# A change to a kernel

A Trainium2 kernel in raw Bass. Each change is traced through the code before it is run; then its result is given, and at the end why.

## The inputs

From the reference program:

~~~python
kernel_name = 'mk_recurrent_d4_jaxref_r8_a13bc9'
~~~

The reference program's inputs, by name, type and shape:

~~~text
L0_attn_x: float32 [4, 1024, 128]
L0_attn_fwd_in_proj_w: float32 [548, 128]
L0_attn_fwd_conv_w: float32 [288, 1, 4]
L0_attn_fwd_conv_b: float32 [288]
L0_attn_fwd_dt_bias: float32 [4]
L0_attn_fwd_A_log: float32 [4]
L0_attn_fwd_Dp: float32 [4]
L0_attn_fwd_norm_w: float32 [256]
L0_attn_fwd_out_proj_w: float32 [128, 256]
L0_attn_bwd_in_proj_w: float32 [548, 128]
L0_attn_bwd_conv_w: float32 [288, 1, 4]
L0_attn_bwd_conv_b: float32 [288]
L0_attn_bwd_dt_bias: float32 [4]
L0_attn_bwd_A_log: float32 [4]
L0_attn_bwd_Dp: float32 [4]
L0_attn_bwd_norm_w: float32 [256]
L0_attn_bwd_out_proj_w: float32 [128, 256]
L0_attn_layer_out_proj_w: float32 [128, 256]
L0_attn_layer_scale: float32 [128]
L0_ffn_w_fc: float32 [512, 128]
L0_ffn_b_fc: float32 [512]
L0_ffn_w_proj: float32 [128, 512]
L0_ffn_b_proj: float32 [128]
L1_attn_w_in: float32 [128, 384]
L1_attn_b_in: float32 [384]
L1_attn_w_out: float32 [128, 128]
L1_attn_b_out: float32 [128]
L1_ffn_W1: float32 [512, 128]
L1_ffn_b1: float32 [512]
L1_ffn_W2: float32 [128, 512]
L1_ffn_b2: float32 [128]
L1_ffn_scale: float32 []
L2_attn_Wqkv: float32 [128, 384]
L2_attn_bqkv: float32 [384]
L2_attn_Wproj: float32 [128, 128]
L2_attn_bproj: float32 [128]
L2_ffn_router_w: float32 [32, 128]
L2_ffn_router_bias: float32 [32]
L2_ffn_gate_w: float32 [32, 128, 128]
L2_ffn_up_w: float32 [32, 128, 128]
L2_ffn_down_w: float32 [32, 128, 128]
L2_ffn_sgate_w: float32 [512, 128]
L2_ffn_sup_w: float32 [512, 128]
L2_ffn_sdown_w: float32 [128, 512]
L3_attn_Wq: float32 [128, 128]
L3_attn_bq: float32 [128]
L3_attn_Wk: float32 [128, 128]
L3_attn_bk: float32 [128]
L3_attn_Wv: float32 [128, 128]
L3_attn_bv: float32 [128]
L3_attn_Wo: float32 [128, 128]
L3_attn_bo: float32 [128]
L3_ffn_W1: float32 [8, 128, 512]
L3_ffn_b1: float32 [8, 512]
L3_ffn_W2: float32 [8, 512, 128]
L3_ffn_b2: float32 [8, 128]
L3_ffn_Wr: float32 [128, 8]
L3_ffn_br: float32 [8]
~~~

## The kernel

This version passes the check below. Parts that the changes do not touch are left out, as marked.

~~~python
from contextlib import ExitStack, contextmanager
from dataclasses import dataclass
import math
import numpy as np
import concourse.bass as bass
from concourse import mybir
F32 = mybir.dt.float32
BF16 = mybir.dt.bfloat16
U32 = mybir.dt.uint32
I32 = mybir.dt.int32
ALU = mybir.AluOpType
ACT = mybir.ActivationFunctionType
# ... lines 13 to 16 left out
NT = T // P
HALF = 512
# ... lines 19 to 43 left out
E2, TOPK, SHARED = 32, 4, 4
E3 = 8
CH = HID // P
TILES2 = E2 + TOPK * BATCH * T // P
TILES3 = E3 + BATCH * T // P
TOK_TILES = BATCH * NT
# ... lines 50 to 74 left out
def build_program(nc, a, out, ctx):
# ... lines 76 to 80 left out
    def sem(name):
        s = sem_scope[0].enter_context(nc.semaphore(name))
        sems.append(s)
        return s
# ... lines 85 to 138 left out
    x2_rows, y2_rows, x3_rows, y3_rows = (
        nc.dram_tensor(name, (tiles * P, width), F32, kind="Internal").ap()
        for name, tiles, width in (("x2_rows", TILES2, D), ("y2_rows", TILES2, D), ("x3_rows", TILES3, D + 1),
# ... lines 142 to 146 left out
    def mamba_layer(seqs):
        n_ = "l0_"
# ... lines 149 to 152 left out
        NA = 2
# ... lines 154 to 237 left out
        with ExitStack() as c:
# ... lines 239 to 288 left out
            slots = [ps(c, f"{n_}job{i}", [P, 2, HALF]) for i in range(NA)]
# ... lines 290 to 300 left out
            (ring_made, ring_v, ring_a, zeroed, tapped, silued, link_s, gs, mm_s, st_s, ym, yg_s, sq_s, fin_s, sum_s, std_s, final_s,
             bw_s, xdt_s, cd_s, wlast_s) = (
                sem(n_ + k) for k in ("ring_made", "ring_v", "ring_a", "zeroed", "tapped", "silued", "link", "gs", "mm_s", "st_s", "ym",
                                      "yg_s", "sq_s", "fin_s", "sum_s", "std_s", "final_s", "bw_s", "xdt_s", "cd_s", "wlast_s"))
            b_moved = [sem(f"{n_}b_moved{i}") for i in range(2)]
            b_zeroed, bias_zeroed = sem(n_ + "b_zeroed"), sem(n_ + "bias_zeroed")
            ln_sum, ln_centre, ln_square, ln_var, ln_std, ln_rstd, ln_norm = (
                sem(n_ + k) for k in ("ln_sum", "ln_centre", "ln_square", "ln_var", "ln_std", "ln_rstd", "ln_norm"))
            ts_abs, ts_exped, ts_wed, ts_logged, ts_dted, ts_decay, ts_cutted, da_s = (
                sem(n_ + k) for k in ("ts_abs", "ts_exped", "ts_wed", "ts_logged", "ts_dted", "ts_decay", "ts_cutted", "da_s"))
            q_filled, q_tmp, q_done, hm_s, h_round, hq_s, s_gated, updated = (
                sem(n_ + k) for k in ("q_filled", "q_tmp", "q_done", "hm_s", "h_round", "hq_s", "s_gated", "updated"))
            first_x, in_ident, in_alog, in_bias, in_quant, in_dt, in_conv, in_sel, in_z, in_comb, in_rest, taps_in = (
                sem(n_ + k) for k in ("first_x", "in_ident", "in_alog", "in_bias", "in_quant", "in_dt", "in_conv", "in_sel", "in_z", "in_comb",
                                      "in_rest", "taps_in"))
            consts_s, alog_s, bias_s, b_cols, w_rounded = (
                sem(n_ + k) for k in ("consts_s", "alog_s", "bias_s", "b_cols", "w_rounded"))
            ids_set = sem(n_ + "ids_set")
# ... lines 319 to 327 left out
            def slot_of(e):
                return slots[ring_at[e] % NA]
# ... lines 330 to 340 left out
            with nc.Block() as block:
# ... lines 342 to 384 left out
                def _(pe):
                    pe.wait_ge(zeroed, 4)
                    for e in order:
                        kind = e[0]
                        if kind in ring_kinds:
# ... lines 390 to 392 left out
                            slot = slots[r % NA]
# ... lines 394 to 678 left out
                def _(dve):
                    link = linker(dve, link_s)
                    dve.wait_ge(zeroed, 4)
                    for e in dve_order:
# ... lines 683 to 738 left out
                        elif kind == "conv":
# ... lines 740 to 742 left out
                            for back in range(1, TAPS):
                                ins = dve.scalar_tensor_tensor(to[:, back:], flat(e)[:, 0:T - back],
                                                               W["cw_xc"][:, u % 2, k, TAPS - 1 - back:TAPS - back], to[:, back:],
                                                               ALU.mult, ALU.add)
                                if back + 1 < TAPS:
# ... lines 748 to 998 left out
    def attention_layers(seqs, first_loads, second_loads, x_slots, experts, shares):
# ... lines 1000 to 1007 left out
        NP_, NR = 3, 3
# ... lines 1009 to 1026 left out
        ahead = max_events(0)
        unit_end = []
        for u in range(len(units)):
            later = max_events(u + 1) if u + 1 < len(units) else []
            ahead += later[:BEHIND] + [("turn_max", *units[u])]
            unit_end.append(len(ahead))
            ahead += later[BEHIND:]
# ... lines 1034 to 1036 left out
        due[STEPS * NGB] = len(ahead)
# ... lines 1038 to 1097 left out
        for k in range(TOPK):
# ... lines 1099 to 1101 left out
        spread([("place", b, k, t) for b in range(BATCH) for k in range(TOPK) for t in range(NT)],
# ... lines 1103 to 1107 left out
        for G in range(NGB):
            for s, (ch, j) in enumerate(key_steps):
                for pair in range(2):
# ... lines 1111 to 1115 left out
                    order += ahead[done:goal]
# ... lines 1117 to 1148 left out
        with ExitStack() as c:
# ... lines 1150 to 1170 left out
            idx = sb(c, n + "idx", [P, TOPK, N])
# ... lines 1172 to 1198 left out
            w_loaded, w2_loaded, ones_set, acc_clear, qk_stored, m_stored = (
                sem(n + k) for k in ("w_loaded", "w2_loaded", "ones_set", "acc_clear", "qk_stored", "m_stored"))
            qk_loaded = [sem(f"{n}qk_loaded{i}") for i in range(NQ)]
            pads_set = sem(n + "pads_set")
            m_loaded = [sem(f"{n}m_loaded{i}") for i in range(2)]
            ring_made, ring_v, ring_a, m_ready, st_made, exped, pv_done, o_evac, step, astep = (
                sem(n + k) for k in ("ring_made", "ring_v", "ring_a", "m_ready", "st_made", "exped", "pv_done", "o_evac",
                                     "step", "astep"))
            cut0, rest0, cut1, rest1 = (sem(n + k) for k in ("cut0", "rest0", "cut1", "rest1"))
            ln_sum, ln_centre, ln_square, ln_var, ln_std, ln_rstd, ln_norm = (
                sem(n + k) for k in ("ln_sum", "ln_centre", "ln_square", "ln_var", "ln_std", "ln_rstd", "ln_norm"))
            rows_loaded, even_s, gate_s, updated = (
                sem(n + k) for k in ("rows_loaded", "even_s", "gate_s", "updated"))
            base_in, above_s, base_made, base_s, base_stored = (
                sem(n + k) for k in ("base_in", "above_s", "base_made", "base_s", "base_stored"))
            summed, m_first, m_second, m_padded = (sem(n + k) for k in ("summed", "m_first", "m_second", "m_padded"))
            r_exped, topped, taken_s, counted, hot_s, slot_s, slots_set, chosen_s, experts_in = (
                sem(n + k) for k in ("r_exped", "topped", "taken_s", "counted", "hot_s", "slot_s", "slots_set",
# ... lines 1217 to 1233 left out
            with nc.Block() as block:
                @block.sync
                def _(sp):
# ... lines 1237 to 1245 left out
                    for e in order:
# ... lines 1247 to 1259 left out
                        elif kind == "load":
                            G = e[1]
# ... lines 1262 to 1300 left out
                def _(pool):
# ... lines 1302 to 1360 left out
                    for b in range(BATCH):
                        pool.wait_ge(placed[b], 16 * TOPK * NT)
                @block.tensor
                def _(pe):
# ... lines 1365 to 1369 left out
                    for e in order:
# ... lines 1371 to 1428 left out
                        elif kind == "values":
                            _, G, ch, j = e
                            k_at = at[e]
                            v, chunk = G // NG, 2 * G + ch
                            pe.wait_ge(exped, 2 * (k_at + 1))
# ... lines 1434 to 1440 left out
                            for h in range(GH):
                                ins = pe.matmul(acc[h * SLOT:h * SLOT + DH + 1, lo:HALF], v_aug[:, v % 2, j, G % NG * GH + h],
                                                prob[:, k_at % NP_, h, lo:HALF], start=j == 0, stop=j == 4 * ch + 3,
# ... lines 1444 to 1543 left out
                        elif kind in ("total", "earlier"):
                            half = e[1]
                            slot = ring(e)
                            pe.wait_ge(taken_s, TOPK * BATCH)
# ... lines 1548 to 1551 left out
                def _(act):
                    for e in order:
# ... lines 1554 to 1557 left out
                        if kind == "scores":
                            _, G, ch, j, pair = e
                            s = at[e]
                            k_at = at[("values", G, ch, j)]
                            act.wait_ge(st_made, s + 1)
                            if (k_at, pair) == (2, 0):
                                act.wait_ge(base_stored, 16)
                            if pair == 0 and k_at >= NP_:
                                act.wait_ge(pv_done, k_at - NP_ + 1)
                            lo = span(ch, j)
                            act.activation(prob[:, k_at % NP_, 2 * pair:2 * pair + 2, lo:HALF], sring[s % 2][:, :, lo:HALF],
# ... lines 1569 to 1646 left out
                def _(dve):
# ... lines 1648 to 1650 left out
                    for e in order:
# ... lines 1652 to 1681 left out
                        elif kind == "turn_out":
# ... lines 1683 to 1688 left out
                            elif g == 0 and v >= BATCH + 2:
                                dve.wait_ge(placed[v - BATCH - 2], 16 * TOPK * NT)
# ... lines 1691 to 1760 left out
                        elif kind == "r_top":
# ... lines 1762 to 1773 left out
                            dve.tensor_scalar(idx[:, :, mine].rearrange("p k t -> p t k"), at8[:, :, 0:TOPK], -1.0, float(E2), ALU.mult, ALU.add
                                              ).then_inc(topped, 1)
                            link(dve.tensor_reduce(r_sum, best8[:, :, 0:TOPK], X, ALU.add))
                            link(dve.tensor_scalar(r_sum, r_sum, 1e-12, None, ALU.max))
                            link(dve.reciprocal(r_sum, r_sum))
                            link(dve.tensor_tensor(shares[:, :, mine].rearrange("p k t -> p t k"), best8[:, :, 0:TOPK], bcast(r_sum, TOPK), ALU.mult))
# ... lines 1780 to 1805 left out
                        elif kind == "r_taken":
# ... lines 1807 to 1811 left out
                            for k in range(TOPK):
# ... lines 1813 to 1815 left out
                                else:
                                    dve.wait_ge(taken_s, TOPK * b + k)
                                    link(dve.tensor_tensor(hit, rank_b([P, NT, E2]), here, ALU.is_equal))
                                    dve.tensor_tensor(by_tile, by_tile, hit, ALU.add).then_inc(taken_s, 1)
                            dve.wait_ge(taken_s, TOPK * (b + 1))
# ... lines 1821 to 1823 left out
                        elif kind == "r_slot":
# ... lines 1825 to 1828 left out
                            if k == TOPK - 1:
# ... lines 1830 to 1835 left out
    def place(pool, q, rows, slots):
        for k in range(slots.shape[1]):
            for t in range(NT):
                at = q.b * NT + t
                pool.indirect_dma_start(rows, bass.IndirectOffsetOnAxis(slots[:, k, at:at + 1], 0), q.rows[:, t], None,
                                        bounds_check=rows.shape[0] - 1).then_inc(placed[q.b], 16)
    def fetch(pool, dst, rows, slots, t, arrived):
        pool.indirect_dma_start(dst, None, rows, bass.IndirectOffsetOnAxis(slots[:, t:t + 1], 0),
                                bounds_check=rows.shape[0] - 1).then_inc(arrived, 16)
    def routed_tiles(experts, x_rows, y_rows, weights, loads):
# ... lines 1846 to 1854 left out
        with ExitStack() as c:
# ... lines 1856 to 1865 left out
            held_loaded = [sem(f"{n}held_loaded{k}") for k in range(len(bounds) - 1)]
            x_loaded = [sem(f"{n}x_loaded{i}") for i in range(2)]
            w_kept, turned, x_kept, up_made, sg_ready, h_ready, dn_made, y_out, loaded = (
                sem(n + k) for k in ("w_kept", "turned", "x_kept", "up_made", "sg_ready", "h_ready", "dn_made", "y_out", "loaded"))
# ... lines 1870 to 1885 left out
            with nc.Block() as block:
# ... lines 1887 to 1957 left out
                def _(act):
                    def load(it, half):
                        act.dma_start(xs[:, half], half_tiles(x_view, it, half)).then_inc(x_loaded[half], 16)
                    def keep(it, q, ahead):
# ... lines 1962 to 1965 left out
                        if ahead and 2 * (q + 1) % hb == 0:
                            load(it + 1, 2 * q // hb)
                    def steps(it, ahead=True):
                        keep(it, 0, ahead)
                        for k in range(body):
                            s = it * body + k
                            if k % 2 == 0 and k // 2 + 1 < pairs:
                                keep(it, k // 2 + 1, ahead)
# ... lines 1974 to 1981 left out
                    steps(iters - 1, ahead=False)
# ... lines 1983 to 2009 left out
    def switch_tiles(experts, x_rows, y_rows, held):
# ... lines 2011 to 2016 left out
        with ExitStack() as c:
# ... lines 2018 to 2026 left out
            x_loaded = [sem(f"{n}x_loaded{i}") for i in range(2)]
            w_kept, turned, x_kept, up_made, h_ready, dn_made, y_out, ids_kept = (
                sem(n + k) for k in ("w_kept", "turned", "x_kept", "up_made", "h_ready", "dn_made", "y_out", "ids_kept"))
# ... lines 2030 to 2131 left out
                        dve.wait_ge(dn_made, at + 2)
                        made_y = psd[p2 % 2][:, 0:2 * D].rearrange("p (k d) -> p k d", k=2)
                        r = at % room_w
                        dve.tensor_tensor(y[:, half, at % hb:at % hb + 2], made_y, w[:, r:r + 2, width - D:width], ALU.add).then_inc(y_out, 1)
                    for s in range(room_w):
                        keep_weights(s)
                    keep_ids(0)
                    for p2 in range(n_tiles // 2):
                        at = 2 * p2
                        if at % hb == 0 and at + hb < n_tiles:
                            keep_ids(at // hb + 1)
                        keep(p2)
                        for s in range(at + room_w, min(at + room_w + 2, n_tiles)):
                            keep_weights(s)
    def between_layers(seqs2, seqs3, slots, shares, hot, taken):
        n_ = "b_"
        NR, NB = 3, 5
        PER = NT // 4
        timed = []
        def put(pos, *events):
            timed.extend((pos, e) for e in events)
        for b in range(BATCH):
            for i in range(2 * SHARED):
                put(b - 0.47 + 0.08 * i, ("sh", b, i // 2, i % 2))
            for q, (summed_at, gate_at) in enumerate(((0.42, 0.515), (0.64, 0.655), (0.88, 0.895), (1.13, 1.145))):
                put(b + 0.19 + 0.04 * q, ("so", b, q))
                put(b + 0.25 * q, ("gather", b, q))
                put(b + summed_at, ("comb", b, q))
                put(b + gate_at, ("gate", b, q))
                put(b + gate_at + 0.01, ("upd", b, q))
            for at_, e in ((1.17, "ln_sum"), (1.18, "ln_centre"), (1.20, "ln_square"), (1.22, "ln_var"), (1.24, "ln_std"),
                           (1.26, "ln_norm"), (1.29, "ln_turn"), (1.31, "logits"), (1.315, "r_exp"), (1.32, "r_hot")):
                put(b + at_, (e, b))
            if b + 1 < BATCH:
                for tp in range(NT // 2):
                    put(b + 1.34 + 0.05 * tp, ("qkv", b, tp))
                put(b + 1.57, ("kv", b))
                put(b + 1.65, ("q_turn", b))
                put(b + 1.73, ("y", b, 0))
                put(b + 1.81, ("y", b, 1))
                put(b + 1.89, ("out_turn", b))
                put(b + 1.97, ("out_proj", b))
        order = [e for _, e in sorted(timed, key=lambda v: v[0])]
        ring_kinds = ("sh", "so", "ln_turn", "qkv", "q_turn", "y", "out_turn", "out_proj")
        by_dve = {"sh", "y"}
        ring_order = [e for e in order if e[0] in ring_kinds]
        ring_at = {e: i for i, e in enumerate(ring_order)}
        order_of = {"sh": [e for e in order if e[0] == "sh"]}
        at, seen = {}, {}
        for e in order:
            at[e] = seen.get(e[0], 0)
            seen[e[0]] = at[e] + 1
        with ExitStack() as c:
            back = sb(c, n_ + "back", [P, NB, TOPK, PER, D])
            sg = sb(c, n_ + "sg", [P, 2, HALF])
            h = sb(c, n_ + "h", [P, SHARED, T])
            acc = sb(c, n_ + "acc", [P, 2, NT, D])
            gate = sb(c, n_ + "gate", [P, NT, D])
            prod = sb(c, n_ + "prod", [P, PER, D])
            sq = sb(c, n_ + "sq", [P, NT, D])
            ln = sb(c, n_ + "ln", [P, 5, NT])
            qk = sb(c, n_ + "qk", [P, NT, 2 * D])
            top = sb(c, n_ + "top", [P, NT, 2 * NH])
            v = sb(c, n_ + "v", [P, NT, D + 1])
            qT = sb(c, n_ + "qT", [P, T])
            kv = sb(c, n_ + "kv", [P, D + NH])
            den = sb(c, n_ + "den", [P, NT, NH])
            att = sb(c, n_ + "att", [P, NT, D])
            attT = sb(c, n_ + "attT", [P, T])
            slots_ps = [ps(c, f"{n_}job{i}", [P, 2, HALF]) for i in range(NR)]
            pskv = ps(c, n_ + "pskv", [P, D + 1])
            psl = ps(c, n_ + "psl", [P, BATCH, NT, E3])
            pr = sb(c, n_ + "pr", [P, NT, E3])
            eq = sb(c, n_ + "eq", [P, NT, E3])
            best = sb(c, n_ + "best", [P, NT])
            token = sb(c, n_ + "token", [P, 3, BATCH, NT])
            total, nmean, ss, sd, rstd = (ln[:, i] for i in range(5))
            (ring_made, ring_v, ring_a, sg_s, summed, gate_s, prod_s, updated, link_s, qk_sub, exped, kv_made, kv_s, ones_s) = (
                sem(n_ + k) for k in ("ring_made", "ring_v", "ring_a", "sg_s", "summed", "gate_s", "prod_s", "updated", "link",
                                      "qk_sub", "exped", "kv_made", "kv_s", "ones_s"))
# ... lines 2212 to 2218 stand in the diff
                by[who] += 1
                freed.append((ring_v if who == "v" else ring_a, by[who]))
            def freed_of(*e):
                return freed[ring_at[e]]
            def made(*e):
                return ring_made, ring_at[e] + 1
            def slot_of(e):
                return slots_ps[ring_at[e] % NR]
            def flat(e):
                return slot_of(e)[:].rearrange("p a b -> p (a b)")
            def tiles_of(q):
                return slice(q * PER, (q + 1) * PER)
            with nc.Block() as block:
                @block.sync
                def _(sp):
                    sp.wait_ge(ids_filled, 16)
                @block.gpsimd
                def _(pool):
                    pool.memset(v[:, :, D:D + 1], 1.0).then_inc(ones_s, 1)
                    for e in order:
# ... lines 2239 to 2251 stand in the diff
                    for e in order:
                        kind, b = e[0], e[1]
                        if kind in ring_kinds:
                            r = ring_at[e]
                            if r >= NR:
                                pe.wait_ge(*freed[r - NR])
                            slot = slots_ps[r % NR]
                        if kind == "sh":
                            _, _, m, half = e
                            for u in range(2):
                                ins = pe.matmul(slot[:, u], shared_w[:, m, u * D:(u + 1) * D], seqs2[b].cols(half), start=True, stop=True)
                            ins.then_inc(ring_made, 1)
                        elif kind == "so":
                            pe.wait_ge(*freed_of("sh", b, SHARED - 1, 1))
                            for j in range(PER):
                                t, to = e[2] * PER + j, slot[:, 0, j * P:(j + 1) * P]
                                for m in range(SHARED):
                                    ins = pe.matmul(to, h[:, m, t * P:(t + 1) * P], shared_w[:, m, 2 * D:3 * D],
                                                    start=m == 0, stop=m == SHARED - 1)
                            ins.then_inc(ring_made, 1)
                        elif kind == "ln_turn":
                            pe.wait_ge(ln_norm, b + 1)
                            for t in range(NT):
                                ins = pe.transpose(slot[:, t // 4, t % 4 * P:(t % 4 + 1) * P], seqs3[b].xn[:, t], ident[:])
                            ins.then_inc(ring_made, 1)
                        elif kind == "logits":
                            pe.matmul(psl[:, b], ones_sq[:], B["l3_rbias"].unsqueeze(1).to_broadcast([P, NT, E3]), start=True, stop=False)
                            pe.wait_ge(*freed_of("ln_turn", b))
                            for t in range(NT):
                                ins = pe.matmul(psl[:, b, t], tile_cols(seqs3[b].xT, t), W["l3_router"][:], start=False, stop=t == NT - 1)
                            ins.then_inc(logits_made, 1)
                        elif kind == "qkv":
                            pe.wait_ge(*freed_of("ln_turn", b))
                            for k in range(2):
                                pe.matmul(slot[:, k, 0:3 * D], tile_cols(seqs3[b].xT, 2 * e[2] + k), wqkv[:], start=True, stop=False)
                                ins = pe.matmul(slot[:, k, 0:3 * D], ones_sq[:], B["l3_bqkv"], start=False, stop=True)
                            ins.then_inc(ring_made, 1)
                        elif kind == "kv":
                            pe.wait_ge(ones_s, 1)
                            pe.wait_ge(exped, NT // 2 * (b + 1))
                            pe.wait_ge(*freed_of("qkv", b, NT // 2 - 1))
                            if b:
                                pe.wait_ge(kv_s, b)
                            for t in range(NT):
                                ins = pe.matmul(pskv[:], qk[:, t, D:2 * D], v[:, t], start=t == 0, stop=t == NT - 1)
                            ins.then_inc(kv_made, 1)
                        elif kind == "q_turn":
                            for t in range(NT):
                                ins = pe.transpose(slot[:, t // 4, t % 4 * P:(t % 4 + 1) * P], qk[:, t, 0:D], ident[:])
                            ins.then_inc(ring_made, 1)
                        elif kind == "y":
                            pe.wait_ge(kv_s, b + 1)
                            pe.wait_ge(*freed_of("q_turn", b))
                            for k in range(4):
                                t = 4 * e[2] + k
                                ins = pe.matmul(slot[:, k // 2, k % 2 * 256:k % 2 * 256 + D + NH], qT[:, t * P:(t + 1) * P], kv[:],
                                                start=True, stop=True)
                            ins.then_inc(ring_made, 1)
                        elif kind == "out_turn":
                            pe.wait_ge(*freed_of("y", b, 1))
                            for t in range(NT):
                                ins = pe.transpose(slot[:, t // 4, t % 4 * P:(t % 4 + 1) * P], att[:, t], ident[:])
                            ins.then_inc(ring_made, 1)
                        elif kind == "out_proj":
                            pe.wait_ge(*freed_of("out_turn", b))
                            for half in range(2):
                                pe.matmul(slot[:, half].rearrange("p (t d) -> p t d", d=D), ones_sq[:],
                                          B["l3_bo"].unsqueeze(1).to_broadcast([P, NT // 2, D]), start=True, stop=False)
                                for t in range(4 * half, 4 * half + 4):
                                    ins = pe.matmul(slot[:, half, t % 4 * P:(t % 4 + 1) * P], tile_cols(attT, t), wo[:],
                                                    start=False, stop=t % 4 == 3)
                            ins.then_inc(ring_made, 1)
                @block.scalar
                def _(act):
                    for e in order:
                        kind, b = e[0], e[1]
                        if kind in ring_kinds and kind not in ("y", "qkv"):
                            act.wait_ge(*made(*e))
                        if kind == "sh":
                            i = at[e]
                            if i >= 2:
                                act.wait_ge(*freed[ring_at[order_of["sh"][i - 2]]])
                            act.activation(sg[:, i % 2], slot_of(e)[:, 0], ACT.Silu).then_inc(sg_s, 1)
                        elif kind == "so":
                            if b >= 2:
                                act.wait_ge(gate_s, 4 * (b - 1))
                            act.copy(acc[:, b % 2, tiles_of(e[2])].rearrange("p t d -> p (t d)"), slot_of(e)[:, 0, 0:PER * D]).then_inc(ring_a, 1)
                        elif kind == "gate":
                            act.wait_ge(summed, at[e] + 1)
                            if b:
                                act.wait_ge(prod_s, 4 * (b - 1) + e[2] + 1)
                            act.activation(gate[:, tiles_of(e[2])], acc[:, b % 2, tiles_of(e[2])], ACT.Silu).then_inc(gate_s, 1)
                        elif kind == "ln_square":
                            act.wait_ge(ln_centre, b + 1)
                            act.activation(sq[:], seqs3[b].xn, ACT.Square).then_inc(ln_square, 1)
                        elif kind == "ln_std":
                            act.wait_ge(ln_var, b + 1)
                            act.activation(sd, ss, ACT.Sqrt, scale=1.0 / D, bias=eps_col[:, 0:1]).then_inc(ln_std, 1)
                        elif kind == "ln_turn":
                            act.copy(seqs3[b].xT, flat(e)).then_inc(ring_a, 1)
                        elif kind == "r_exp":
                            act.wait_ge(r_shifted, b + 1)
                            act.activation(pr[:], pr[:], ACT.Exp).then_inc(r_exped, 1)
                        elif kind == "qkv":
                            ts = slice(2 * e[2], 2 * e[2] + 2)
                            act.wait_ge(qk_sub, at[e] + 1)
                            if b:
                                act.wait_ge(kv_made, b)
                            act.copy(v[:, ts, 0:D], slot_of(e)[:, :, 2 * D:3 * D]).then_inc(ring_a, 1)
                            act.activation(qk[:, ts], qk[:, ts], ACT.Exp).then_inc(exped, 1)
                        elif kind == "q_turn":
                            if b:
                                act.wait_ge(*made("y", b - 1, 1))
                            act.copy(qT[:], flat(e)).then_inc(ring_a, 1)
                        elif kind == "out_turn":
                            if b:
                                act.wait_ge(*made("out_proj", b - 1))
                            act.copy(attT[:], flat(e)).then_inc(ring_a, 1)
                        elif kind == "out_proj":
                            act.copy(seqs3[b].s_att.rearrange("p t d -> p (t d)"), flat(e)).then_inc(ring_a, 1)
                @block.vector
                def _(dve):
                    link = linker(dve, link_s)
                    dve.memset(token[:, 0], 1.0)
                    link(dve.memset(token[:, 1], float(P)))
                    flat_token = token[:].rearrange("p k b t -> p k (b t)")
                    link(dve.tensor_tensor_scan(flat_token[:, 2], flat_token[:, 0], flat_token[:, 1], -float(P), ALU.mult, ALU.add))
                    for q in seqs3:
                        dve.tensor_scalar(q.rows[:, :, D], token[:, 2, q.b], partition[:], None, ALU.add)
                    for e in order:
                        kind, b = e[0], e[1]
                        if kind == "sh":
                            _, _, m, half = e
                            if b:
                                dve.wait_ge(*made("so", b - 1, 3))
                            dve.wait_ge(sg_s, at[e] + 1)
                            dve.tensor_tensor(h[:, m, half * HALF:(half + 1) * HALF], sg[:, at[e] % 2], slot_of(e)[:, 1], ALU.mult
                                              ).then_inc(ring_v, 1)
                        elif kind == "comb":
# ... lines 2391 to 2397 stand in the diff
                                    ins = dve.scalar_tensor_tensor(acc[:, b % 2, t], back[:, i % NB, k, j], shares[:, k, b * NT + t:b * NT + t + 1],
                                                                   acc[:, b % 2, t], ALU.mult, ALU.add)
                                if k + 1 < TOPK:
                                    link(ins)
                                else:
                                    ins.then_inc(summed, 1)
                        elif kind == "upd":
                            ts = tiles_of(e[2])
                            dve.wait_ge(gate_s, at[e] + 1)
                            if at[e]:
                                dve.wait_ge(updated, at[e])
                            dve.tensor_tensor(prod[:], seqs2[b].s_att[:, ts], gate[:, ts], ALU.mult).then_inc(prod_s, 1)
                            dve.wait_ge(prod_s, at[e] + 1)
                            dve.tensor_tensor(seqs2[b].x[:, ts], seqs2[b].x[:, ts], prod[:], ALU.add).then_inc(updated, 1)
                        elif kind == "ln_sum":
                            dve.wait_ge(updated, 4 * (b + 1))
                            if b:
                                dve.wait_ge(ln_norm, b)
                            link(dve.tensor_reduce(total, seqs3[b].x, X, ALU.add))
                            dve.tensor_scalar(nmean, total, -1.0 / D, None, ALU.mult).then_inc(ln_sum, 1)
                        elif kind == "ln_centre":
                            dve.wait_ge(ln_sum, b + 1)
                            dve.tensor_tensor(seqs3[b].xn, seqs3[b].x, bcast(nmean, D), ALU.add).then_inc(ln_centre, 1)
                        elif kind == "ln_var":
                            dve.wait_ge(ln_square, b + 1)
                            dve.tensor_reduce(ss, sq[:], X, ALU.add).then_inc(ln_var, 1)
                        elif kind == "ln_norm":
                            dve.wait_ge(ln_std, b + 1)
                            link(dve.reciprocal(rstd, sd))
                            dve.wait_ge(ln_centre, b + 1)
                            dve.tensor_tensor(seqs3[b].xn, seqs3[b].xn, bcast(rstd, D), ALU.mult).then_inc(ln_norm, 1)
                        elif kind == "logits":
                            dve.wait_ge(logits_made, b + 1)
                            link(dve.tensor_reduce(best[:], psl[:, b], X, ALU.max))
                            dve.tensor_tensor(pr[:], psl[:, b], bcast(best[:], E3), ALU.subtract).then_inc(r_shifted, 1)
                        elif kind == "r_hot":
                            mine = slice(b * NT, (b + 1) * NT)
                            rank = W["rank8"][:].unsqueeze(1).to_broadcast([P, NT, E3])
                            dve.wait_ge(r_exped, b + 1)
                            link(dve.tensor_reduce(best[:], pr[:], X, ALU.add))
                            link(dve.reciprocal(best[:], best[:]))
                            link(dve.tensor_tensor(pr[:], pr[:], bcast(best[:], E3), ALU.mult))
                            link(dve.tensor_reduce(best[:], pr[:], X, ALU.max))
                            link(dve.tensor_tensor(eq[:], pr[:], bcast(best[:], E3), ALU.is_equal))
                            link(dve.tensor_tensor(eq[:], eq[:], rank, ALU.mult))
                            link(dve.tensor_reduce(best[:], eq[:], X, ALU.max))
                            link(dve.tensor_tensor(hot[:, mine], rank, bcast(best[:], E3), ALU.is_equal))
                            link(dve.tensor_copy(taken[:, :, mine].rearrange("p e t -> p t e"), hot[:, mine]))
                        elif kind == "qkv":
                            ts = slice(2 * e[2], 2 * e[2] + 2)
                            dve.wait_ge(*made(*e))
                            if b:
                                dve.wait_ge(*made("q_turn", b - 1))
                            src = slot_of(e)[:, :, 0:2 * D].rearrange("p k (h e) -> p k h e", e=DH)
                            link(dve.tensor_reduce(top[:, ts], src, X, ALU.max))
                            dve.tensor_tensor(qk[:, ts].rearrange("p k (h e) -> p k h e", e=DH), src, bcast(top[:, ts], DH), ALU.subtract
                                              ).then_inc(qk_sub, 1)
                        elif kind == "kv":
                            dve.wait_ge(kv_made, b + 1)
                            if b:
                                dve.wait_ge(*made("y", b - 1, 1))
                            dve.tensor_tensor(kv[:, 0:D], pskv[:, 0:D], W["head_mask"][:], ALU.mult)
                            dve.tensor_scalar(kv[:, D:], W["head_ones"][:], pskv[:, D:D + 1], None, ALU.mult).then_inc(kv_s, 1)
                        elif kind == "y":
                            ts = slice(4 * e[2], 4 * e[2] + 4)
                            dve.wait_ge(*made(*e))
                            y = slot_of(e)[:].rearrange("p a (b c) -> p (a b) c", b=2)
                            link(dve.tensor_scalar(den[:, ts], y[:, :, D:D + NH], 1e-6, None, ALU.add))
                            link(dve.reciprocal(den[:, ts], den[:, ts]))
                            if b:
                                dve.wait_ge(*made("out_turn", b - 1))
                            dve.tensor_tensor(att[:, ts].rearrange("p t (h e) -> p t h e", e=DH),
                                              y[:, :, 0:D].rearrange("p t (h e) -> p t h e", e=DH), bcast(den[:, ts], DH), ALU.mult
                                              ).then_inc(ring_v, 1)
    def linear_attention(q, seqs, hot, taken, slots, experts, held, weights, bases):
        n, xT = f"a3{q.b}_", q.xT
        n_tiles, N = experts.shape[-1], TOK_TILES
        with ExitStack() as c:
            att = sb(c, n + "att", [P, NT, D])
            attT = sb(c, n + "attT", [P, T])
# ... lines 2478 to 2487 left out
            made, freed, v_out, exped, kv_s, kvb_s, turned, kept, y_s, y_out, step, ones_s, out_turned, out_kept, out_made = (
                sem(n + s) for s in ("made", "freed", "v_out", "exped", "kv_s", "kvb_s", "turned", "kept",
                                     "y_s", "y_out", "step", "ones_s", "out_turned", "out_kept", "out_made"))
            within = sb(c, n + "within", [P, E3, N])
            before = sb(c, n + "before", [P, E3, N])
# ... lines 2493 to 2498 left out
            held_loaded, masked, counted, slots_set = (sem(n + k) for k in ("held_loaded", "masked", "counted", "slots_set"))
            with nc.Block() as block:
# ... lines 2501 to 2508 left out
                def _(pool):
# ... lines 2510 to 2513 left out
                    for s in seqs:
                        place(pool, s, x3_rows, slots)
# ... lines 2516 to 2557 left out
                def _(dve):
# ... lines 2559 to 2576 left out
                    dve.tensor_copy(slots[:], slot_f[:]).then_inc(slots_set, 1)
# ... lines 2578 to 2613 left out
    def finish(seqs, y_rows, out):
        n, halves = "f_", 2 * len(seqs)
        HT = NT // 2
        with ExitStack() as c:
# ... lines 2618 to 2621 left out
            y_loaded = [sem(f"{n}y_loaded{i}") for i in range(halves)]
            gate_s, prod_s, updated, stored, warm_s = (sem(n + k) for k in ("gate_s", "prod_s", "updated", "stored", "warm_s"))
# ... lines 2624 to 2660 left out
    with ExitStack() as c:
        xn_all, xnT_all, att2 = sb(c, "l2_xn", [P, BATCH, NT, D]), sb(c, "l2_xnT", [P, BATCH, T]), sb(c, "l2_att", [P, 2, NT, D])
        slots, shares = sb(c, "l2_slots", [P, TOPK, TOK_TILES], U32), sb(c, "l2_shares", [P, TOPK, TOK_TILES])
# ... lines 2664 to 2666 left out
        with ExitStack() as c2:
# ... lines 2668 to 2670 left out
            with layer():
                attention_layers(seqs1 + seqs, first, second, slots, experts, shares)
        loads = weights(c, [("l2_shared", [P, SHARED, 3 * D]), ("l3_wqkv", [P, 3 * D]), ("l3_wo", [P, D]), ("head_mask", [P, D]),
                            ("head_ones", [P, NH]), ("l3_router", [P, E3]), ("rank8", [P, E3]), ("tile_ids", [1, TILES2])])
        with layer():
            routed_tiles(experts, x2_rows, y2_rows, a["l2_experts"], loads)
# ... lines 2677 to 2680 left out
        with layer():
            between_layers(seqs, seqs3, slots, shares, hot3, taken3)
# ... lines 2683 to 2710 left out
    for _ in range(PARTS):
# ... lines 2712 to 2805 left out
~~~

## The check

Each version is built for the chip and then run in the instruction-level simulator with its race detector on. The run must end, and the outputs must be finite and agree with the reference within bounds. A version can fail by a data race, a semaphore race, a deadlock, NaN or inf, wrong values, a read of memory that it has not written, or a refusal by the build. The simulator fills memory that was never written with NaN and refuses most reads of bytes that still belong to an earlier tile. The race detector takes semaphore waits and drains, with what follows from them, as order. Queue order serves between TensorE's matmuls and transposes, except in the row-tile case below; on another engine it does not order a compute instruction's write after an earlier compute instruction's read, whatever the distance. It also counts as data races, when nothing orders them, two engines on one PSUM bank and 32-partition quadrant, reads included; two matmuls from different row tiles of one tiling mode into one bank and quadrant; and two Pool instructions in which different Q7 cores both read or both write the same 16 partitions, the cores being counted from each operand's start partition. A wait on an engine's compute instruction covers its earlier compute instructions. Most reads of SBUF or PSUM bytes last written under another tensor's name are refused, padding included.

## Change 1, to the kernel above

~~~diff
--- before.py
+++ after.py
@@ -2212,7 +2212,7 @@
             logits_made, r_shifted, r_exped = (sem(n_ + k) for k in ("logits_made", "r_shifted", "r_exped"))
             ln_sum, ln_centre, ln_square, ln_var, ln_std, ln_norm = (
                 sem(n_ + k) for k in ("ln_sum", "ln_centre", "ln_square", "ln_var", "ln_std", "ln_norm"))
-            back_s = [sem(f"{n_}back{i}") for i in range(NB)]
+            back_s = [[sem(f"{n_}back{t}_{i}") for i in range(NB)] for t in range(PER)]
             freed, by = [], {"a": 0, "v": 0}
             for e in ring_order:
                 who = "v" if e[0] in by_dve else "a"
@@ -2239,13 +2239,14 @@
                         if e[0] == "gather":
                             _, b, q = e
                             k_at = at[e]
-                            if k_at:
-                                pool.wait_ge(back_s[(k_at - 1) % NB], 16 * PER * TOPK * ((k_at - 1) // NB + 1))
                             if k_at >= NB:
                                 pool.wait_ge(summed, k_at - NB + 1)
                             for t in range(PER):
+                                if k_at:
+                                    pool.wait_ge(back_s[t][(k_at - 1) % NB], 16 * TOPK * ((k_at - 1) // NB + 1))
                                 for k in range(TOPK):
-                                    fetch(pool, back[:, k_at % NB, k, t], y2_rows, slots[:, k], b * NT + q * PER + t, back_s[k_at % NB])
+                                    fetch(pool, back[:, k_at % NB, k, t], y2_rows, slots[:, k], b * NT + q * PER + t,
+                                          back_s[t][k_at % NB])
                 @block.tensor
                 def _(pe):
                     shared_w, wqkv, wo = W["l2_shared"], W["l3_wqkv"], W["l3_wo"]
@@ -2391,7 +2392,8 @@
                             _, _, q = e
                             i = at[e]
                             dve.wait_ge(*freed_of("so", b, q))
-                            dve.wait_ge(back_s[i % NB], 16 * PER * TOPK * (i // NB + 1))
+                            for t in range(PER):
+                                dve.wait_ge(back_s[t][i % NB], 16 * TOPK * (i // NB + 1))
                             for k in range(TOPK):
                                 for j in range(PER):
                                     t = q * PER + j
~~~

### Trace

1. The hunks, in order.
 - Hunk 1: `back_s` changes from a list of NB = 5 semaphores to PER lists of NB, named `b_back{t}_{i}`.
 - Hunk 2, Pool "gather": the wait on the previous gather moves inside the tile loop and becomes per tile, with target `16 * TOPK * (...)`. The `summed` wait now comes first. `fetch` signals `back_s[t][k_at % NB]`.
 - Hunk 3, DVE "comb": one wait becomes PER waits, on `back_s[t][i % NB]`.
 - No tensor, PSUM bank, shape or address changes.

2. Sizes. The transposes fill `slot[:, t // 4, t % 4 * P:...]` of a [P, 2, 512] slot over NT tiles, and the flat slot is copied to `xT`, so NT = 8 and `PER = NT // 4` = 2. TOPK = 4. One gather is 2 × 4 = 8 fetches. The old target was 16·2·4 = 128 per round; each new semaphore gets 4 × 16 = 64 per round, and `16 * TOPK` = 64. The counts agree.

3. Are the names and the index order right? `back_s[t][i]` is outer PER, inner NB; uses are `back_s[t][(k_at - 1) % NB]`, `back_s[t][k_at % NB]` and `back_s[t][i % NB]`, with t in 0..1 and the second index in 0..4. Names run from `b_back0_0` to `b_back1_4`, all distinct. No other use of `back_s` is printed in this layer, and its body is complete. Semaphores grow by 5, from 28 created here to 33, against the 256 on the core, of which some are reserved. The body of `layer()` is left out; `sem` enters `sem_scope[0]`, and `mamba_layer` alone names over 60, so this layer is not the large one.

4. Pool trips by hand.
 - k_at = 0: no waits; 4 fetches on [0][0], 4 on [1][0].
 - k_at = 1: t = 0 waits [0][0] ≥ 64, issues 4 on [0][1]; t = 1 waits [1][0] ≥ 64, issues 4 on [1][1].
 - k_at = 5: waits `summed` ≥ 1, then [0][4] ≥ 64, issues on [0][0], which goes from 64 to 128; likewise t = 1.
 - k_at = 6: waits `summed` ≥ 2 and [0][0] ≥ 16·4·(5//5+1) = 128. Correct.
 - The last, k_at = 4·BATCH − 1, follows the same formula; its completion is awaited by its comb.

5. Can more descriptors be outstanding now? The old code held at most one gather, 8 fetches. Now, at t = 0 of gather k, gather k−1 may have its t = 1 fetches pending (4), plus 4 new: 8. At t = 1, gather k−1's t = 1 has been awaited, leaving 4 of t = 0 plus 4 new: 8. Gather k−2 was fully awaited during k−1. The peak stays 8, so the carveout that the Trainium skill's hang page warns about sees no larger load.

6. Can different increments meet one wait? The DMA page warns that two in-flight DMAs sharing a semaphore may fill each other's count. Four fetches share [t][s], but every wait takes the full 64 of a round. The next round on [t][s] is gather k+5, behind `pool.wait_ge(summed, k_at - NB + 1)`, that is, `summed` ≥ k+1. That increment comes from comb k, after DVE waited on both [0][s] and [1][s]. Pool's own wait for round k sits in gather k+1, earlier in its queue than gather k+5. Closed by the `summed` line.

7. Does overlap between gathers k−1 and k touch shared bytes? Destinations are `back[:, k_at % NB, k, t]`, so neighbouring gathers use different slots modulo 5, and within one gather (k, t) differ. `y2_rows` and `slots` are only read. Two fetches therefore write disjoint bytes.

8. Is a slot refilled while comb still reads it? For k_at = 5, slot 0 was read by comb 0. Comb order follows gather order: positions b+0.42, 0.64, 0.88, 1.13, then 1.42 for the next b. `ins.then_inc(summed, 1)` is on the last read, and a wait on it covers earlier DVE instructions. The `summed` wait still precedes the whole tile loop, so both tiles are guarded.

9. Does DVE read before the data lands? Comb i waits [0][i % 5] and [1][i % 5] at 64·(i//5+1): comb 0 at 64, comb 5 at 128. Both are awaited. The loop variable `t` is overwritten later by `t = q * PER + j`, after its last use as a semaphore index.

10. Can the reordered Pool waits lock? Gather k needs comb k−5, which needs gather k−5 and `freed_of("so", ...)`; neither depends on gather k. Gather k−1's fetches are already issued when Pool waits on `summed`, so they finish unaided. No cycle appears.

11. Weighing. No fault was found. The riskiest new access is gather k's t = 0 writes while gather k−1's t = 1 is still in flight; the distinct `k_at % NB` slots and separate semaphores close it, with `summed` guarding reuse. What remains is the unseen semaphore scoping. The forecast is that the version passes.

Verdict before the run: it passes the check (chance of passing: 95 in 100).

### Result

The version passed the check. It also gave the right result on a Trainium2 chip.

## Why change 1 passed

A near version failed with a semaphore race:

~~~text
SemaphoreRace: Pool (I-28648) waits for semaphore $156 b_back0 >= 16, which can be met by Pool (I-28636) (incremented it to 16) and also by Pool (I-28645) (incremented it to 64): on hardware the wait may pass after either.
~~~

From that version to this one:

~~~diff
--- before.py
+++ after.py
@@ -2213,5 +2213,5 @@
             ln_sum, ln_centre, ln_square, ln_var, ln_std, ln_norm = (
                 sem(n_ + k) for k in ("ln_sum", "ln_centre", "ln_square", "ln_var", "ln_std", "ln_norm"))
-            back_s = [sem(f"{n_}back{i}") for i in range(NB)]
+            back_s = [[sem(f"{n_}back{t}_{i}") for i in range(NB)] for t in range(PER)]
             freed, by = [], {"a": 0, "v": 0}
             for e in ring_order:
@@ -2243,11 +2243,9 @@
                                 pool.wait_ge(summed, k_at - NB + 1)
                             for t in range(PER):
+                                if k_at:
+                                    pool.wait_ge(back_s[t][(k_at - 1) % NB], 16 * TOPK * ((k_at - 1) // NB + 1))
                                 for k in range(TOPK):
-                                    i, ahead = t * TOPK + k, PER * TOPK // 2
-                                    if i >= ahead:
-                                        pool.wait_ge(back_s[k_at % NB], 16 * (PER * TOPK * (k_at // NB) + i - ahead + 1))
-                                    elif k_at:
-                                        pool.wait_ge(back_s[(k_at - 1) % NB], 16 * (PER * TOPK * ((k_at - 1) // NB) + i + ahead + 1))
-                                    fetch(pool, back[:, k_at % NB, k, t], y2_rows, slots[:, k], b * NT + q * PER + t, back_s[k_at % NB])
+                                    fetch(pool, back[:, k_at % NB, k, t], y2_rows, slots[:, k], b * NT + q * PER + t,
+                                          back_s[t][k_at % NB])
                 @block.tensor
                 def _(pe):
@@ -2395,5 +2393,6 @@
                             i = at[e]
                             dve.wait_ge(*freed_of("so", b, q))
-                            dve.wait_ge(back_s[i % NB], 16 * PER * TOPK * (i // NB + 1))
+                            for t in range(PER):
+                                dve.wait_ge(back_s[t][i % NB], 16 * TOPK * (i // NB + 1))
                             for k in range(TOPK):
                                 for j in range(PER):
~~~

The easiest place to break was the wait that lets Pool run about one gather ahead. In the near version all eight fetches of a gather raised one `back_s[k_at % NB]`. At k_at = 0 and i = 4 its `i - ahead + 1` wait asks for 16·(0 + 4 − 4 + 1) = 16, after four fetches have been issued. That is the printed `b_back0 >= 16`; I-28636 and I-28645 are likely the first and fourth fetch. Any one of the four may land first, so 16 does not identify a fetch.

The rule is in the message, and the Trainium skill's DMA page agrees: DMAs in flight that share a semaphore fill each other's count, and the writes of two DMAs are not ordered.

Here `back_s[t][...]` separates the two tiles, and each wait asks `16 * TOPK * (...)` = 64 per round, the sum of all four fetches on that semaphore. No subset reaches it. The next round on the same semaphore is five gathers later, behind `pool.wait_ge(summed, k_at - NB + 1)`, which follows comb's waits on both tiles. Comb therefore reads `back` only after all eight fetches, and the slot is refilled only after that comb.

The trace in hindsight. The forecast was right. Step 6 decided it: full 64 per round, and gather k+5 held behind `summed` ≥ k+1. Step 2's 64, step 3's 28 to 33 semaphores, step 4's 64 and 128 and step 5's peak of 8 fetches all recount correctly. Step 3's semaphore budget rested on the left-out body of `layer()`; the passing build settles it. The passing simulator run settles steps 7 to 10 for the checker, and the right result on the chip is reported separately.

To carry over. When a wait on DMA completions is split into finer pieces, check that each wait's target is the sum of every increment on that semaphore, except those ordered after the wait or after the increments that it counts. To wait for part of a batch, as here for one tile's four fetches, give that part its own semaphore, unless the rest of the batch is ordered after that part or after the wait.
